# A change to a kernel

A Trainium2 kernel in Tile for eight cores. Each change is traced through the code before it is run; then its result is given, and at the end why.

## The inputs

From the reference program:

~~~python
kernel_name = 'mk_conv_seq_d2_conv_nchw256_r2_9fb0ec'
_drawn_inputs = setup_float32
def setup_float32(seed: int=0):
    np.random.seed(seed)
    _w = jnp.asarray
    def _rec_inputs():
        import jax
        import jax.numpy as jnp
        _gk = jax.random.key(0)
        x = 7.22e-05 + 1 * jax.random.normal(jax.random.fold_in(_gk, 1), (8, 128, 32, 32), jnp.float32)
        return x
    x = _rec_inputs()
    def _L0_conv_setup():
        import jax, jax.numpy as jnp
        import numpy as np
        C = 128
        C_BAR = C // 8
        key = jax.random.key(0)
        ks = jax.random.split(key, 8)
        B, H, W = (8, 32, 32)
        s = lambda fan_in: 1.0 / np.sqrt(fan_in)
        x = jax.random.normal(ks[0], (B, C, H, W), dtype=jnp.float32)
        Wf = jax.random.normal(ks[1], (C_BAR, C), dtype=jnp.float32) * s(C)
        bf = jax.random.normal(ks[2], (C_BAR,), dtype=jnp.float32) * 0.01
        Wg = jax.random.normal(ks[3], (C_BAR, C), dtype=jnp.float32) * s(C)
        bg = jax.random.normal(ks[4], (C_BAR,), dtype=jnp.float32) * 0.01
        Wh = jax.random.normal(ks[5], (C, C), dtype=jnp.float32) * s(C)
        bh = jax.random.normal(ks[6], (C,), dtype=jnp.float32) * 0.01
        gamma = jnp.full((1,), 0.5, dtype=jnp.float32)
        return {'x': x, 'Wf': Wf, 'bf': bf, 'Wg': Wg, 'bg': bg, 'Wh': Wh, 'bh': bh, 'gamma': gamma}
    _L0_conv_all = _L0_conv_setup()
    _L0_conv_in = {k: v for k, v in _L0_conv_all.items() if k in ('Wf', 'bf', 'Wg', 'bg', 'Wh', 'bh', 'gamma')}
    del _L0_conv_all
    def _L1_conv_setup():
        import jax, jax.numpy as jnp
        import numpy as np
        NUM_GROUPS = 32
        NUM_FEATURES = 128
        EPS = 1e-05
        key = jax.random.key(0)
        x = jax.random.normal(key, (32, NUM_FEATURES, 32, 32), dtype=jnp.float32)
        gamma = jnp.ones((NUM_FEATURES,), jnp.float32)
        beta = jnp.zeros((NUM_FEATURES,), jnp.float32)
        return {'x': x, 'gamma': gamma, 'beta': beta}
    _L1_conv_all = _L1_conv_setup()
    _L1_conv_in = {k: v for k, v in _L1_conv_all.items() if k in ('gamma', 'beta')}
    del _L1_conv_all
    return {'x': x, 'L0_conv_Wf': _L0_conv_in['Wf'], 'L0_conv_bf': _L0_conv_in['bf'], 'L0_conv_Wg': _L0_conv_in['Wg'], 'L0_conv_bg': _L0_conv_in['bg'], 'L0_conv_Wh': _L0_conv_in['Wh'], 'L0_conv_bh': _L0_conv_in['bh'], 'L0_conv_gamma': _L0_conv_in['gamma'], 'L1_conv_gamma': _L1_conv_in['gamma'], 'L1_conv_beta': _L1_conv_in['beta']}
def setup_float32(seed=0):
    import zlib
    import numpy as np
    out = dict(_drawn_inputs(seed))
    spreads = {'L1_conv_gamma': (1.0, 0.2), 'L1_conv_beta': (0.0, 0.1)}
    factors = {'L0_conv_bf': 5.102, 'L0_conv_bg': 8.0, 'L0_conv_bh': 3.777}
    for name, (base, spread) in spreads.items():
        noise = np.random.default_rng([zlib.crc32(name.encode()), seed]).standard_normal(out[name].shape)
        drawn = base * np.exp(spread * noise) if base else spread * noise
        out[name] = jnp.asarray(drawn.astype(out[name].dtype))
    for name, factor in factors.items():
        out[name] = (out[name] * factor).astype(out[name].dtype)
    return out
def setup_inputs():
    return {k: jnp.asarray(v).astype(jnp.bfloat16) for k, v in setup_float32(0).items()}
~~~

## The kernel

This version passes the check below.

~~~python
from concourse import mybir
from concourse.masks import make_identity
from concourse.libnrt import ArmIdentity
from concourse.kernels.custom_comms.operand import get_peer_info
F32 = mybir.dt.float32
BF16 = mybir.dt.bfloat16
F16 = mybir.dt.float16
I32 = mybir.dt.int32
U32 = mybir.dt.uint32
U16 = mybir.dt.uint16
ALU = mybir.AluOpType
AF = mybir.ActivationFunctionType
AX = mybir.AxisListType
NB, C, N = 8, 128, 1024
CB = 16
NCH = 8
GROUPS = [list(range(8))]
CHIP_NODE = 128
Z_LO, Z_HI = 1e-25, 1e25
def input_shard_spec():
    return {"x": (("core_a", "core_b", "hbm"), None, None, None)}
def _routes():
    pa = {}
    for k in range(CHIP_NODE):
        arm = ArmIdentity(k, n=CHIP_NODE)
        pa[arm.logical] = arm.pa
    routes = {}
    for src, p in pa.items():
        routes[src] = get_peer_info(p, pa[src - src % 8])
    counts = {
        sum(bin(routes[base + r].peer_dma_mask).count("1") for r in range(1, 8))
        for base in range(0, CHIP_NODE, 8)
    }
    assert len(counts) == 1
    return routes, counts.pop()
def kernel(tc, ins, outs):
    nc = tc.nc
    out = outs[0]
    x = ins["x"][0].rearrange("c h w -> c (h w)")
    outv = out.rearrange("b c h w -> c b (h w)")
    routes, arrivals = _routes()
    with (
        tc.manual_schedule(),
        tc.sbuf_pool(name="const", bufs=1) as cp,
        tc.sbuf_pool(name="work", bufs=1) as wp,
        tc.sbuf_pool(name="p", bufs=4) as pp,
        tc.sbuf_pool(name="small", bufs=3) as sp,
        tc.psum_pool(name="ps_1", bufs=1) as ps1,
    ):
        x_sb = wp.tile([C, N], BF16, name="x_sb")
        wf = cp.tile([CB, C], BF16, name="wf")
        wg = cp.tile([CB, C], BF16, name="wg")
        wh = cp.tile([C, C], BF16, name="wh")
        bf = cp.tile([CB, 1], BF16, name="bf")
        bhB = cp.tile([C, C], BF16, name="bhB")
        gam = cp.tile([C, 1], BF16, name="gam")
        g1 = cp.tile([C, 1], BF16, name="g1")
        b1 = cp.tile([C, 1], BF16, name="b1")
        g1f = cp.tile([C, 1], F32, name="g1f")
        b1f = cp.tile([C, 1], F32, name="b1f")
        warm = cp.tile([C, 512], BF16, name="warm")
        ident = cp.tile([C, C], BF16, name="ident")
        onesf = cp.tile([C, C], F32, name="onesf")
        A = cp.tile([C, C], BF16, name="A")
        bv = cp.tile([C, 1], F32, name="bv")
        whT = cp.tile([C, C], BF16, name="whT")
        gamf = cp.tile([C, 1], F32, name="gamf")
        gbh = cp.tile([C, C], F32, name="gbh")
        ident16 = cp.tile([C, C], F16, name="ident16")
        iota3 = cp.tile([C, 3, C], U16, name="iota3")
        v = wp.tile([C, N], BF16, name="v")
        hT = wp.tile([C, NCH, C], F32, name="hT")
        yT = wp.tile([C, NCH, C + 1], BF16, name="yT")
        y_bf = wp.tile([C, N], BF16, name="y_bf")
        y_all = wp.tile([C, NB, N], BF16, name="y_all")
        cs_all = wp.tile([C, NB, 66], F32, name="cs_all")
        cs = wp.tile([C, 66], F32, name="cs")
        zs = wp.tile([C, NCH], F32, name="zs")
        z2 = wp.tile([C, 2], F32, name="z2")
        nc.vector.memset(warm[:], 0.0)
        nc.gpsimd.dma_start(out=bf[:], in_=ins["L0_conv_bf"][:].unsqueeze(1))
        nc.sync.dma_start(out=wf[:], in_=ins["L0_conv_Wf"][:, :])
        nc.scalar.dma_start(out=wg[:], in_=ins["L0_conv_Wg"][:, :])
        nc.sync.dma_start(out=x_sb[:, 0:512], in_=x[:, 0:512])
        nc.scalar.dma_start(out=x_sb[:, 512:1024], in_=x[:, 512:1024])
        nc.sync.dma_start(out=wh[:], in_=ins["L0_conv_Wh"][:, :])
        nc.sync.dma_start(out=bhB[:], in_=ins["L0_conv_bh"][:].unsqueeze(0).to_broadcast([C, C]))
        nc.scalar.dma_start(out=gam[:], in_=ins["L0_conv_gamma"][:].unsqueeze(0).to_broadcast([C, 1]))
        nc.scalar.preload_act_table_set("natural_log_exp_and_others")
        make_identity(nc, ident[:])
        onesb = cp.tile([C, C], BF16, name="onesb")
        nc.vector.memset(onesb[:], 1.0)
        nc.vector.memset(yT[:, :, C : C + 1], 1.0)
        pid = nc.partition_id()
        def keep_warm(o, n, cols=128):
            for _ in range(n):
                nc.tensor.matmul(o[:, 0:cols], lhsT=warm[:, 0:C], rhs=warm[:, 0:cols], start=True, stop=True)
        with tc.psum_pool(name="ps_st", bufs=1) as st:
            pA = st.tile([C, 512], F32, name="pA")
            pB = st.tile([C, 512], F32, name="pB")
            pV0 = st.tile([C, 512], F32, name="pV0")
            pV1 = st.tile([C, 512], F32, name="pV1")
            keep_warm(pV1, 2, 512)
            keep_warm(pV1, 1)
            nc.tensor.matmul(pA[:, 0:C], lhsT=wf[:], rhs=wg[:], start=True, stop=True)
            nc.tensor.matmul(pB[:, 0:1], lhsT=wg[:], rhs=bf[:], start=True, stop=True)
            nc.vector.tensor_copy(out=A[:], in_=pA[:, 0:C])
            nc.vector.tensor_copy(out=bv[:], in_=pB[:, 0:1])
            keep_warm(pV1, 3)
            nc.tensor.matmul(pV0[:, 0:128], lhsT=A[:], rhs=x_sb[:, 0:128], start=True, stop=True)
            nc.vector.tensor_scalar(out=v[:, 0:128], in0=pV0[:, 0:128], scalar1=bv[:, 0:1], scalar2=None, op0=ALU.add)
            nc.tensor.matmul(pV1[:, 0:384], lhsT=A[:], rhs=x_sb[:, 128:512], start=True, stop=True)
            nc.scalar.activation(v[:, 128:512], pV1[:, 0:384], AF.Identity, bias=bv[:, 0:1])
            pW = st.tile([C, 1024], BF16, name="pA")
            nc.tensor.transpose(pW[:, 0:C], wh[:], ident[:])
            nc.vector.tensor_copy(out=whT[:], in_=pW[:, 0:C])
            s0 = [ps1.tile([C, 512], F32, name=f"hp{h}") for h in range(2)]
            for h in range(2):
                nc.tensor.matmul(s0[h][:], lhsT=v[:, 0:128], rhs=x_sb[:, h * 512 : h * 512 + 512], start=True, stop=True)
            nc.vector.tensor_copy(out=gamf[:], in_=gam[:])
            nc.vector.tensor_scalar(out=gbh[:], in0=bhB[:], scalar1=gamf[:, 0:1], scalar2=None, op0=ALU.mult)
            nc.vector.tensor_copy(out=ident16[:], in_=ident[:])
            nc.vector.memset(onesf[:], 1.0)
        with tc.psum_pool(name="ps_s", bufs=2, reuse_waits="tile") as pss:
            def scores(i):
                s = pss.tile([C, 1024], F32, name="s")
                for h in range(2):
                    sl = slice(h * 512, h * 512 + 512)
                    nc.tensor.matmul(s[:, sl], lhsT=v[:, i * 128 : i * 128 + 128], rhs=x_sb[:, sl], start=True, stop=True)
                return s
            def values(q):
                hp = ps1.tile([C, 4, C], F32, name=f"hp{q}")
                for k in range(4):
                    i = q * 4 + k
                    nc.tensor.matmul(hp[:, k, :], lhsT=x_sb[:, i * 128 : i * 128 + 128], rhs=whT[:], start=(k == 0), stop=(k == 3), skip_group_check=True)
                return hp
            def keep_values(q, hp, lo=0, hi=4):
                n = hi - lo
                nc.vector.scalar_tensor_tensor(out=hT[:, q * 4 + lo : q * 4 + hi, :], in0=hp[:, lo:hi, :], scalar=gamf[:, 0:1], in1=gbh[:].unsqueeze(1).to_broadcast([C, n, C]), op0=ALU.mult, op1=ALU.add)
            def residual(b):
                y = ps1.tile([C, 4, C], F32, name=("yTa", "yTb")[b])
                for k in range(4):
                    j = b * 4 + k
                    nc.tensor.matmul(y[:, k, :], lhsT=x_sb[:, j * 128 : j * 128 + 128], rhs=ident[:], start=(k == 0), stop=False, skip_group_check=True)
                return y
            def probs(i, s, safe):
                P = pp.tile([C, N], BF16, name="P")
                if safe:
                    nm = sp.tile([C, 1], F32, name="nm")
                    nc.vector.tensor_reduce(out=nm[:], in_=s[:], axis=AX.X, op=ALU.max, negate=True)
                    nc.scalar.activation(P[:], s[:], AF.Exp, bias=nm[:, 0:1], accum_out=zs[:, i : i + 1])
                elif isinstance(s, list):
                    for h in range(2):
                        nc.scalar.activation(P[:, h * 512 : h * 512 + 512], s[h][:], AF.Exp, accum_out=z2[:, h : h + 1])
                    nc.vector.tensor_tensor(out=zs[:, i : i + 1], in0=z2[:, 0:1], in1=z2[:, 1:2], op=ALU.add)
                else:
                    nc.scalar.activation(P[:], s[:], AF.Exp, accum_out=zs[:, i : i + 1])
                return P
            def scaled(i):
                rr = sp.tile([C, 1], F32, name="rr")
                nc.vector.reciprocal(rr[:], zs[:, i : i + 1])
                hn = sp.tile([C, C], BF16, name="hn")
                nc.vector.tensor_scalar(out=hn[:], in0=hT[:, i, :], scalar1=rr[:, 0:1], scalar2=None, op0=ALU.mult)
                return hn
            def mix(i, P, hn, ys):
                for j in range(NCH):
                    nc.tensor.matmul(ys[j // 4][:, j % 4, :], lhsT=P[:, j * 128 : j * 128 + 128], rhs=hn[:], start=False, stop=(i == NCH - 1), skip_group_check=True)
            def finish(ys, check=False):
                ysq = wp.tile([C, NCH, C], BF16, name="ysq")
                if check:
                    lo = wp.tile([C, NCH], F32, name="lo")
                    cnt = wp.tile([C, 1], F32, name="cnt")
                    nc.vector.tensor_scalar(out=lo[:], in0=zs[:], scalar1=Z_LO, scalar2=None, op0=ALU.is_ge)
                    nc.vector.scalar_tensor_tensor(out=lo[:], in0=zs[:], scalar=Z_HI, in1=lo[:], op0=ALU.is_le, op1=ALU.mult, accum_out=cnt[:])
                for k in (0, 2):
                    nc.vector.tensor_copy(out=yT[:, k : k + 2, 0:C], in_=ys[0][:, k : k + 2, :])
                    nc.scalar.copy(yT[:, 4 + k : 6 + k, 0:C], ys[1][:, k : k + 2, :])
                for eng, k in ((nc.gpsimd, 0), (nc.vector, 2), (nc.vector, 4)):
                    eng.tensor_tensor(out=ysq[:, k : k + 2, :], in0=yT[:, k : k + 2, 0:C], in1=yT[:, k : k + 2, 0:C], op=ALU.mult)
                nc.scalar.activation(ysq[:, 6:8, :], yT[:, 6:8, 0:C], AF.Square)
                G = pss.tile([C, 1024], F32, name="s")
                sqb = ps1.tile([C, 512], F32, name="hp0")
                for j in (0, 1, 4, 5, 2, 3, 6, 7):
                    nc.tensor.matmul(G[:, 0 : C + 1], lhsT=yT[:, j, 0:C], rhs=yT[:, j, :], start=(j == 0), stop=(j == 7))
                order = (2, 3, 0, 1, 6, 7, 4, 5)
                for j in order:
                    nc.tensor.matmul(sqb[:, 0:C], lhsT=onesb[:], rhs=ysq[:, j, :], start=(j == order[0]), stop=(j == order[-1]), skip_group_check=True)
                    nc.tensor.matmul(sqb[:, C : C + 1], lhsT=ysq[:, j, :], rhs=onesb[:, 0:1], start=False, stop=(j == order[-1]), skip_group_check=True)
                if check:
                    fl = ps1.tile([C, 512], F32, name="hp1")
                    nc.tensor.matmul(fl[0:1, 0:1], lhsT=onesf[:, 0:1], rhs=cnt[:], start=True, stop=True)
                tp = [ps1.tile([C, 1024], BF16, name=n) for n in ("yTa", "yTb")]
                for j in range(NCH):
                    nc.tensor.transpose(tp[j // 4][:, (j % 4) * 128 : (j % 4) * 128 + 128], yT[:, j, 0:C], ident[:])
                r = wp.tile([C, C + 1], F32, name="r")
                st_ = wp.tile([C, 2], F32, name="st_")
                nc.vector.tensor_scalar(out=st_[:, 0:1], in0=G[:, C : C + 1], scalar1=1.0 / 4096.0, scalar2=None, op0=ALU.mult)
                nc.scalar.activation(r[:], sqb[:, 0 : C + 1], AF.Ln)
                nc.vector.tensor_scalar(out=st_[:, 1:2], in0=sqb[:, C : C + 1], scalar1=1.0 / 4096.0, scalar2=1e-5 / 4.0, op0=ALU.mult, op1=ALU.add)
                if check:
                    nc.scalar.copy(flag[:], fl[0:1, 0:1])
                    keep_warm(ps1.tile([C, 512], F32, name="hp1"), 6)
                nc.scalar.activation(r[:], r[:], AF.Exp, scale=-0.5)
                nc.scalar.activation(y_bf[:, 0:512], tp[0][:, 0:512], AF.Copy, scale=g1f[:, 0:1])
                hilo = cs[:, 64:66].bitcast(BF16).rearrange("p (t h) -> p t h", h=2)
                nc.vector.tensor_copy(out=hilo[:, :, 0], in_=st_[:])
                nc.vector.tensor_tensor(out=hilo[:, :, 1], in0=st_[:], in1=hilo[:, :, 0], op=ALU.subtract)
                nc.vector.tensor_scalar(out=r[:], in0=r[:], scalar1=1e12, scalar2=None, op0=ALU.min)
                nc.vector.scalar_tensor_tensor(out=cs[:, 0:64].bitcast(F16), in0=G[:, 0:C], scalar=r[:, C : C + 1], in1=r[:, 0:C], op0=ALU.mult, op1=ALU.mult)
                nc.vector.tensor_scalar(out=y_bf[:, 512:1024], in0=tp[1][:, 0:512], scalar1=g1f[:, 0:1], scalar2=None, op0=ALU.mult)
            Ps = [probs(0, s0, False)]
            s_tiles = {1: scores(1), 2: scores(2)}
            pV2 = ps1.tile([C, 512], F32, name="yTb")
            nc.tensor.matmul(pV2[:], lhsT=A[:], rhs=x_sb[:, 512:1024], start=True, stop=True)
            def keep_v2(lo, hi):
                nc.vector.tensor_scalar(out=v[:, 512 + lo : 512 + hi], in0=pV2[:, lo:hi], scalar1=bv[:, 0:1], scalar2=None, op0=ALU.add)
            hp0 = values(0)
            hp1 = values(1)
            ya = residual(0)
            keep_v2(0, 256)
            keep_values(0, hp0, 0, 2)
            Ps.append(probs(1, s_tiles.pop(1), False))
            hn = scaled(0)
            keep_v2(256, 512)
            hn1 = scaled(1)
            s_tiles[3] = scores(3)
            ys = [ya, residual(1)]
            mix(0, Ps[0], hn, ys)
            hn = hn1
            keep_values(0, hp0, 2, 4)
            keep_values(1, hp1)
            with tc.collective(replica_groups=GROUPS, shared_outs=[cs_all[:], y_all[:]], sems=2) as cc:
                nc.gpsimd.iota(iota3[:], pattern=[[0, 3], [1, C]], base=0, channel_multiplier=0)
                nc.gpsimd.dma_start(out=g1[:], in_=ins["L1_conv_gamma"][:].unsqueeze(1))
                nc.gpsimd.dma_start(out=b1[:], in_=ins["L1_conv_beta"][:].unsqueeze(1))
                nc.gpsimd.tensor_copy(out=g1f[:], in_=g1[:])
                nc.gpsimd.tensor_copy(out=b1f[:], in_=b1[:])
                for i in range(1, NCH):
                    if i + 1 < NCH:
                        Ps.append(probs(i + 1, s_tiles.pop(i + 1), False))
                    if i + 3 < NCH:
                        s_tiles[i + 3] = scores(i + 3)
                    if i > 1:
                        hn = scaled(i)
                    mix(i, Ps[i], hn, ys)
                flag = wp.tile([1, 1], I32, name="flag")
                finish(ys, check=True)
                good = nc.values_load(flag[0:1, 0:1], min_val=0, max_val=C * NCH)
                with tc.If(good < C * NCH):
                    ys = [residual(0), residual(1)]
                    for i in range(NCH):
                        s = scores(i)
                        P = probs(i, s, True)
                        hn = scaled(i)
                        mix(i, P, hn, ys)
                    finish(ys)
                for arm in tc.SwitchCoreId([mybir.EngineType.Pool], n=CHIP_NODE):
                    r = arm.logical % 8
                    to = routes[arm.logical]
                    how = dict(pid=to.peer_pid, routing_id=to.peer_routing_id, dma_engine_mask=to.peer_dma_mask)
                    if r == 0:
                        cc.wait_entry_barrier(synchronizes=[])
                    else:
                        cc.remote_dma(cs_all[:, r, :], cs[:], remote_sem=cc.sems[0], **how)
                        for h in (0, 512):
                            cc.remote_dma(y_all[:, r, h : h + 512], y_bf[:, h : h + 512], remote_sem=cc.sems[1], **how)
                with tc.If(pid == 0):
                    CC = pss.tile([C, 1024], F32, name="s")
                    nc.vector.tensor_copy(out=cs_all[:, 0, 64:66], in_=cs[:, 64:66])
                    nc.tensor.matmul(CC[:, 0:C], lhsT=ident16[:], rhs=cs[:, 0:64].bitcast(F16), start=True, stop=False)
                    wps = ps1.tile([C, 512], F32, name="hp0")
                    keep_warm(wps, 10)
                    cc.wait_inc(cc.sems[0], arrivals, acquire=[cs_all[:, 1:NB, :]])
                    cc.wait_inc(cc.sems[1], 2 * arrivals, acquire=[y_all[:, 1:NB, :]])
                    for b in range(1, NB):
                        nc.tensor.matmul(CC[:, 0:C], lhsT=ident16[:], rhs=cs_all[:, b, 0:64].bitcast(F16), start=False, stop=(b == NB - 1))
                    na = wp.tile([C, C], F32, name="na")
                    nc.vector.tensor_scalar(out=na[:].bitcast(I32), in0=CC[:, 0:C].bitcast(I32), scalar1=-2147483648, scalar2=None, op0=ALU.bitwise_or)
                    m8 = wp.tile([C, 8], F32, name="m8")
                    nc.vector.max(out=m8[:], in_=na[:])
                    ix = wp.tile([C, 8], U16, name="ix")
                    nc.vector.max_index(out=ix[:], in_max=m8[:], in_values=na[:])
                    oh = wp.tile([C, 3, C], BF16, name="oh")
                    nc.vector.tensor_tensor(out=oh[:], in0=iota3[:], in1=ix[:, 1:4].unsqueeze(2).to_broadcast([C, 3, C]), op=ALU.is_equal)
                    MT = pss.tile([C, 1024], F32, name="s")
                    nc.tensor.matmul(MT[:, 0:C], lhsT=ident[:], rhs=ident[:], start=True, stop=False)
                    for k in range(3):
                        nc.tensor.matmul(MT[:, 0:C], lhsT=oh[:, k, :], rhs=ident[:], start=False, stop=(k == 2))
                    MTs = wp.tile([C, C], BF16, name="MTs")
                    nc.vector.tensor_copy(out=MTs[:], in_=MT[:, 0:C])
                    gs = pss.tile([C, 1024], F32, name="s")
                    hl = cs_all[:, :, 64:66].bitcast(BF16).rearrange("p b (t h) -> p t b h", h=2)
                    for h in range(2):
                        nc.tensor.matmul(gs[:, 0:16], lhsT=MTs[:], rhs=hl[:, :, :, h], start=(h == 0), stop=(h == 1))
                    var = wp.tile([C, NB], F32, name="var")
                    nm1 = wp.tile([C, NB], F32, name="nm1")
                    rstd = wp.tile([C, NB], F32, name="rstd")
                    d0 = wp.tile([C, 1], F32, name="d0")
                    d = wp.tile([C, NB], F32, name="d")
                    nc.scalar.activation(var[:], gs[:, 0:8], AF.Square)
                    nc.vector.tensor_tensor(out=var[:], in0=gs[:, 8:16], in1=var[:], op=ALU.subtract)
                    nc.vector.tensor_scalar(out=nm1[:], in0=gs[:, 0:8], scalar1=g1f[:, 0:1], scalar2=-1.0, op0=ALU.mult, op1=ALU.mult)
                    nc.scalar.activation(var[:], var[:], AF.Ln)
                    nc.scalar.activation(rstd[:], var[:], AF.Exp, scale=-0.5)
                    nc.vector.tensor_scalar(out=d0[:], in0=nm1[:, 0:1], scalar1=rstd[:, 0:1], scalar2=b1f[:, 0:1], op0=ALU.mult, op1=ALU.add)
                    nc.gpsimd.tensor_tensor(out=d[:], in0=nm1[:], in1=rstd[:], op=ALU.mult)
                    nc.gpsimd.tensor_scalar(out=d[:], in0=d[:], scalar1=b1f[:, 0:1], scalar2=None, op0=ALU.add)
                    o_sb = wp.tile([C, NB, N], BF16, name="o_sb")
                    pieces = [(0, 0, 512), (0, 512, 1024)] + [(b, 0, N) for b in range(1, NB)]
                    for k, (b, lo_, hi_) in enumerate(pieces):
                        src = y_bf if b == 0 else y_all[:, b, :]
                        dd = d0[:, 0:1] if b == 0 else d[:, b : b + 1]
                        nc.vector.tensor_scalar(out=o_sb[:, b, lo_:hi_], in0=src[:, lo_:hi_], scalar1=rstd[:, b : b + 1], scalar2=dd, op0=ALU.mult, op1=ALU.add)
                        eng = nc.sync if k % 2 == 0 else nc.scalar
                        eng.dma_start(out=outv[:, b, lo_:hi_], in_=o_sb[:, b, lo_:hi_])
~~~

## The check

Each version is built for the chip and then run in the instruction-level simulator with its race detector on. The run must end, and the outputs must be finite and agree with the reference within bounds. A version can fail by a data race, a semaphore race, a deadlock, NaN or inf, wrong values, a read of memory that it has not written, or a refusal by the build. The simulator fills memory that was never written with NaN and refuses most reads of bytes that still belong to an earlier tile. Tile gives a tile its slot at its first write; tiles of one tag take their slots in the order in which the code first writes them, while other ready work may be reordered; a deadlock over slots is found when the kernel is built. The race detector takes semaphore waits and drains, with what follows from them, as order. Queue order serves between TensorE's matmuls and transposes, except in the row-tile case below; on another engine it does not order a compute instruction's write after an earlier compute instruction's read, whatever the distance. It also counts as data races, when nothing orders them, two engines on one PSUM bank and 32-partition quadrant, reads included; two matmuls from different row tiles of one tiling mode into one bank and quadrant; and two Pool instructions in which different Q7 cores both read or both write the same 16 partitions, the cores being counted from each operand's start partition. A wait on an engine's compute instruction covers its earlier compute instructions. Most reads of SBUF or PSUM bytes last written under another tensor's name are refused, padding included.

## Change 1, to the kernel above

~~~diff
--- before.py
+++ after.py
@@ -165,48 +165,54 @@
             def mix(i, P, hn, ys):
                 for j in range(NCH):
                     nc.tensor.matmul(ys[j // 4][:, j % 4, :], lhsT=P[:, j * 128 : j * 128 + 128], rhs=hn[:], start=False, stop=(i == NCH - 1), skip_group_check=True)
-            def finish(ys, check=False):
+            r = wp.tile([C, C + 1], F32, name="r")
+            def moments(ys, G, sqb, check=False):
+                good = None
                 ysq = wp.tile([C, NCH, C], BF16, name="ysq")
                 if check:
                     lo = wp.tile([C, NCH], F32, name="lo")
                     cnt = wp.tile([C, 1], F32, name="cnt")
+                    flag = wp.tile([1, 1], I32, name="flag")
+                    fl = pss.tile([C, 1024], F32, name="s")
                     nc.vector.tensor_scalar(out=lo[:], in0=zs[:], scalar1=Z_LO, scalar2=None, op0=ALU.is_ge)
                     nc.vector.scalar_tensor_tensor(out=lo[:], in0=zs[:], scalar=Z_HI, in1=lo[:], op0=ALU.is_le, op1=ALU.mult, accum_out=cnt[:])
+                    nc.tensor.matmul(fl[0:1, 0:1], lhsT=onesf[:, 0:1], rhs=cnt[:], start=True, stop=True)
+                def square(eng, lo_, hi_):
+                    eng.tensor_tensor(out=ysq[:, lo_:hi_, :], in0=yT[:, lo_:hi_, 0:C], in1=yT[:, lo_:hi_, 0:C], op=ALU.mult)
                 for k in (0, 2):
                     nc.vector.tensor_copy(out=yT[:, k : k + 2, 0:C], in_=ys[0][:, k : k + 2, :])
                     nc.scalar.copy(yT[:, 4 + k : 6 + k, 0:C], ys[1][:, k : k + 2, :])
-                for eng, k in ((nc.gpsimd, 0), (nc.vector, 2), (nc.vector, 4)):
-                    eng.tensor_tensor(out=ysq[:, k : k + 2, :], in0=yT[:, k : k + 2, 0:C], in1=yT[:, k : k + 2, 0:C], op=ALU.mult)
+                square(nc.gpsimd, 0, 1)
+                square(nc.vector, 4, 6)
+                square(nc.vector, 2, 4)
+                square(nc.vector, 1, 2)
+                if check:
+                    nc.scalar.copy(flag[:], fl[0:1, 0:1])
                 nc.scalar.activation(ysq[:, 6:8, :], yT[:, 6:8, 0:C], AF.Square)
-                G = pss.tile([C, 1024], F32, name="s")
-                sqb = ps1.tile([C, 512], F32, name="hp0")
                 for j in (0, 1, 4, 5, 2, 3, 6, 7):
                     nc.tensor.matmul(G[:, 0 : C + 1], lhsT=yT[:, j, 0:C], rhs=yT[:, j, :], start=(j == 0), stop=(j == 7))
-                order = (2, 3, 0, 1, 6, 7, 4, 5)
+                order = (0, 4, 5, 2, 3, 1, 6, 7)
                 for j in order:
                     nc.tensor.matmul(sqb[:, 0:C], lhsT=onesb[:], rhs=ysq[:, j, :], start=(j == order[0]), stop=(j == order[-1]), skip_group_check=True)
                     nc.tensor.matmul(sqb[:, C : C + 1], lhsT=ysq[:, j, :], rhs=onesb[:, 0:1], start=False, stop=(j == order[-1]), skip_group_check=True)
                 if check:
-                    fl = ps1.tile([C, 512], F32, name="hp1")
-                    nc.tensor.matmul(fl[0:1, 0:1], lhsT=onesf[:, 0:1], rhs=cnt[:], start=True, stop=True)
+                    good = nc.values_load(flag[0:1, 0:1], min_val=0, max_val=C * NCH)
+                hilo = cs[:, 64:66].bitcast(BF16)
+                for t, src in ((0, G), (1, sqb)):
+                    if t:
+                        nc.scalar.activation(r[:], sqb[:, 0 : C + 1], AF.Ln)
+                    nc.vector.tensor_scalar(out=hilo[:, 2 * t : 2 * t + 1], in0=src[:, C : C + 1], scalar1=1.0 / 4096.0, scalar2=None, op0=ALU.mult)
+                    nc.vector.scalar_tensor_tensor(out=hilo[:, 2 * t + 1 : 2 * t + 2], in0=src[:, C : C + 1], scalar=1.0 / 4096.0, in1=hilo[:, 2 * t : 2 * t + 1], op0=ALU.mult, op1=ALU.subtract)
+                return good
+            def pack(G):
                 tp = [ps1.tile([C, 1024], BF16, name=n) for n in ("yTa", "yTb")]
                 for j in range(NCH):
                     nc.tensor.transpose(tp[j // 4][:, (j % 4) * 128 : (j % 4) * 128 + 128], yT[:, j, 0:C], ident[:])
-                r = wp.tile([C, C + 1], F32, name="r")
-                st_ = wp.tile([C, 2], F32, name="st_")
-                nc.vector.tensor_scalar(out=st_[:, 0:1], in0=G[:, C : C + 1], scalar1=1.0 / 4096.0, scalar2=None, op0=ALU.mult)
-                nc.scalar.activation(r[:], sqb[:, 0 : C + 1], AF.Ln)
-                nc.vector.tensor_scalar(out=st_[:, 1:2], in0=sqb[:, C : C + 1], scalar1=1.0 / 4096.0, scalar2=1e-5 / 4.0, op0=ALU.mult, op1=ALU.add)
-                if check:
-                    nc.scalar.copy(flag[:], fl[0:1, 0:1])
-                    keep_warm(ps1.tile([C, 512], F32, name="hp1"), 6)
+                keep_warm(pss.tile([C, 1024], F32, name="s"), 6)
                 nc.scalar.activation(r[:], r[:], AF.Exp, scale=-0.5)
-                nc.scalar.activation(y_bf[:, 0:512], tp[0][:, 0:512], AF.Copy, scale=g1f[:, 0:1])
-                hilo = cs[:, 64:66].bitcast(BF16).rearrange("p (t h) -> p t h", h=2)
-                nc.vector.tensor_copy(out=hilo[:, :, 0], in_=st_[:])
-                nc.vector.tensor_tensor(out=hilo[:, :, 1], in0=st_[:], in1=hilo[:, :, 0], op=ALU.subtract)
                 nc.vector.tensor_scalar(out=r[:], in0=r[:], scalar1=1e12, scalar2=None, op0=ALU.min)
                 nc.vector.scalar_tensor_tensor(out=cs[:, 0:64].bitcast(F16), in0=G[:, 0:C], scalar=r[:, C : C + 1], in1=r[:, 0:C], op0=ALU.mult, op1=ALU.mult)
+                nc.scalar.activation(y_bf[:, 0:512], tp[0][:, 0:512], AF.Copy, scale=g1f[:, 0:1])
                 nc.vector.tensor_scalar(out=y_bf[:, 512:1024], in0=tp[1][:, 0:512], scalar1=g1f[:, 0:1], scalar2=None, op0=ALU.mult)
             Ps = [probs(0, s0, False)]
             s_tiles = {1: scores(1), 2: scores(2)}
@@ -243,9 +249,8 @@
                     if i > 1:
                         hn = scaled(i)
                     mix(i, Ps[i], hn, ys)
-                flag = wp.tile([1, 1], I32, name="flag")
-                finish(ys, check=True)
-                good = nc.values_load(flag[0:1, 0:1], min_val=0, max_val=C * NCH)
+                sqb, G = [ps1.tile([C, 512], F32, name=n) for n in ("hp0", "hp1")]
+                good = moments(ys, G, sqb, check=True)
                 with tc.If(good < C * NCH):
                     ys = [residual(0), residual(1)]
                     for i in range(NCH):
@@ -253,7 +258,8 @@
                         P = probs(i, s, True)
                         hn = scaled(i)
                         mix(i, P, hn, ys)
-                    finish(ys)
+                    moments(ys, G, sqb)
+                pack(G)
                 for arm in tc.SwitchCoreId([mybir.EngineType.Pool], n=CHIP_NODE):
                     r = arm.logical % 8
                     to = routes[arm.logical]
@@ -269,7 +275,7 @@
                     nc.vector.tensor_copy(out=cs_all[:, 0, 64:66], in_=cs[:, 64:66])
                     nc.tensor.matmul(CC[:, 0:C], lhsT=ident16[:], rhs=cs[:, 0:64].bitcast(F16), start=True, stop=False)
                     wps = ps1.tile([C, 512], F32, name="hp0")
-                    keep_warm(wps, 10)
+                    keep_warm(wps, 14)
                     cc.wait_inc(cc.sems[0], arrivals, acquire=[cs_all[:, 1:NB, :]])
                     cc.wait_inc(cc.sems[1], 2 * arrivals, acquire=[y_all[:, 1:NB, :]])
                     for b in range(1, NB):
@@ -288,28 +294,31 @@
                         nc.tensor.matmul(MT[:, 0:C], lhsT=oh[:, k, :], rhs=ident[:], start=False, stop=(k == 2))
                     MTs = wp.tile([C, C], BF16, name="MTs")
                     nc.vector.tensor_copy(out=MTs[:], in_=MT[:, 0:C])
+                    hl = cs_all[:, :, 64:66].bitcast(BF16).rearrange("p b (t h) -> p t b h", h=2)
+                    ga = ps1.tile([C, 512], F32, name="hp1")
                     gs = pss.tile([C, 1024], F32, name="s")
-                    hl = cs_all[:, :, 64:66].bitcast(BF16).rearrange("p b (t h) -> p t b h", h=2)
-                    for h in range(2):
-                        nc.tensor.matmul(gs[:, 0:16], lhsT=MTs[:], rhs=hl[:, :, :, h], start=(h == 0), stop=(h == 1))
+                    for t in (ga, gs):
+                        for h in range(2):
+                            nc.tensor.matmul(t[:, 0:16], lhsT=MTs[:], rhs=hl[:, :, :, h], start=(h == 0), stop=(h == 1))
+                    msq = wp.tile([C, NB], F32, name="msq")
                     var = wp.tile([C, NB], F32, name="var")
                     nm1 = wp.tile([C, NB], F32, name="nm1")
                     rstd = wp.tile([C, NB], F32, name="rstd")
-                    d0 = wp.tile([C, 1], F32, name="d0")
+                    yc = wp.tile([C, N], BF16, name="yc")
                     d = wp.tile([C, NB], F32, name="d")
-                    nc.scalar.activation(var[:], gs[:, 0:8], AF.Square)
-                    nc.vector.tensor_tensor(out=var[:], in0=gs[:, 8:16], in1=var[:], op=ALU.subtract)
+                    nc.scalar.activation(msq[:], ga[:, 0:8], AF.Square, scale=1.0)
                     nc.vector.tensor_scalar(out=nm1[:], in0=gs[:, 0:8], scalar1=g1f[:, 0:1], scalar2=-1.0, op0=ALU.mult, op1=ALU.mult)
+                    nc.vector.scalar_tensor_tensor(out=var[:], in0=gs[:, 8:16], scalar=1e-5, in1=msq[:], op0=ALU.add, op1=ALU.subtract)
                     nc.scalar.activation(var[:], var[:], AF.Ln)
                     nc.scalar.activation(rstd[:], var[:], AF.Exp, scale=-0.5)
-                    nc.vector.tensor_scalar(out=d0[:], in0=nm1[:, 0:1], scalar1=rstd[:, 0:1], scalar2=b1f[:, 0:1], op0=ALU.mult, op1=ALU.add)
+                    nc.vector.tensor_scalar(out=yc[:], in0=y_bf[:], scalar1=nm1[:, 0:1], scalar2=None, op0=ALU.add)
                     nc.gpsimd.tensor_tensor(out=d[:], in0=nm1[:], in1=rstd[:], op=ALU.mult)
                     nc.gpsimd.tensor_scalar(out=d[:], in0=d[:], scalar1=b1f[:, 0:1], scalar2=None, op0=ALU.add)
                     o_sb = wp.tile([C, NB, N], BF16, name="o_sb")
                     pieces = [(0, 0, 512), (0, 512, 1024)] + [(b, 0, N) for b in range(1, NB)]
                     for k, (b, lo_, hi_) in enumerate(pieces):
-                        src = y_bf if b == 0 else y_all[:, b, :]
-                        dd = d0[:, 0:1] if b == 0 else d[:, b : b + 1]
+                        src = yc if b == 0 else y_all[:, b, :]
+                        dd = b1f[:, 0:1] if b == 0 else d[:, b : b + 1]
                         nc.vector.tensor_scalar(out=o_sb[:, b, lo_:hi_], in0=src[:, lo_:hi_], scalar1=rstd[:, b : b + 1], scalar2=dd, op0=ALU.mult, op1=ALU.add)
                         eng = nc.sync if k % 2 == 0 else nc.scalar
                         eng.dma_start(out=outv[:, b, lo_:hi_], in_=o_sb[:, b, lo_:hi_])
~~~

### Trace

1. Hunks in order.
   - `finish` splits into `moments` (ysq, lo, cnt, flag, fl, yT, sqb, G, r, `hilo`) and `pack` (tp, r, `cs[:, 0:64]`, y_bf). `r` is now allocated once, outside.
   - fl moves from tag `hp1` to tag `s`. G moves from `s` to `hp1`. sqb stays on `hp0`.
   - The squares become Pool 0:1, Vector 4:6, 2:4, 1:2, ScalarE 6:8, and `order` changes.
   - st_ goes; `hilo` is formed straight from PSUM without the epsilon. The warm tile moves to tag `s`.
   - The call site allocates sqb and G before the If; `pack(G)` runs after it.
   - `keep_warm(wps, 14)` replaces 10.
   - The tail adds `ga` on `hp1`, msq and yc, removes d0, and puts 1e-5 into var.

2. PSUM budget and tags. ps_1 holds hp0, hp1, yTa, yTb at one bank each, four in all. ps_s holds two slots of [C,1024] F32, 4 KiB or two banks each, four more. The total stays eight, and no new tag is introduced.

3. Tag `s` by hand. scores(1) to scores(7) alternate slots 0,1,0,1,0,1,0. fl comes next and takes slot 1, last held by scores(6), whose only reader is probs(6). fl needs `cnt`, which needs zs from all eight probs; all of them are issued earlier and none depends on fl. In the If, scores(0) to scores(7) come and go, each freed by its probs. Then come the warm tile, CC, MT and gs. gs needs the slot of a tile whose reads ended before: CC is read into `na`, ahead of MTs. No holder waits on a later tile, so no slot cycle appears.

4. Tags hp0 and hp1. values(0) and values(1) are last read by `keep_values`, before the loop. G and sqb are first written after mix(7). Could the If body want hp0 or hp1 while G is live? Its calls are residual (yTa, yTb), scores (s), `probs(i, s, True)` (P, nm), scaled, mix and moments on the same G and sqb. None asks for those tags. Later wps takes hp0 after sqb's last read, and ga takes hp1 after pack's read of `G[:, 0:C]`, which feeds cs and hence CC. Closed.

5. Tags yTa and yTb: ys is read by the four copies in moments, then tp is first written in pack. On the repair path, residual(0) and residual(1) are new tiles, fully read inside the If before tp. The tp accessors all lie after the If, so neither branch leaves a held slot.

6. Name `r`: the kernel body also assigns `r = arm.logical % 8`, and moments and pack see `r` as a closure. Is it already an integer when pack runs? Both moments calls and `pack(G)` execute before the SwitchCoreId loop, so `r` is still the [C, C+1] tile. After the loop neither function is called. The order of calls settles it.

7. Coverage of ysq and accumulation flags: Pool writes j=0, Vector 4,5,2,3,1, ScalarE 6,7; all eight have one writer. `order = (0, 4, 5, 2, 3, 1, 6, 7)` visits each once. At j=0 the wide matmul has start=True and clears the bank's bits; column C then has start=False on a clear bit and overwrites. As the Trainium skill's PSUM page says, a flagless matmul overwrites where the bit is clear and adds where it is set, so j=4 through 7 accumulate. G is in another bank, so sqb's start cannot clear it. On the repair path both groups start again with True.

8. The flag: fl[0:1,0:1] is written by one matmul with K=128, then ScalarE copies it to the I32 flag, then `values_load` reads it. The flag copy precedes the load in the code, and Tile derives the wait. `good` is returned to the call site; the unchecked call returns None and nothing uses it.

9. `hilo` is now [C,4] BF16 without the rearrange. t=0 writes columns 0 and 1, t=1 writes columns 2 and 3, which is the (t h) layout that `hl` reads later. The high part is bf16(src/4096); the low part is src/4096 minus it. in0 is PSUM and in1 is SBUF, so only one tensor input is from PSUM, which the skill's PSUM page allows. The outputs are 2-byte SBUF elements at 2-byte offsets.

10. Bank sharing in moments: ScalarE's Ln and Vector's tensor_scalar both read sqb in one bank. Is that a collision? They are accesses to one tile, and Tile serializes same-bank pairs of two engines within a tensor. For t=0 Vector reads G in hp1 while TensorE may write sqb in hp0; the banks differ.

11. pack: r has been written by Ln in full (C+1 columns) before Exp, on either path. cs[:, 0:64] and y_bf are written only here, before the sends, and cs 64:66 in moments. All 66 columns have a writer before `cc.remote_dma`. The warm tile is written but never read, so it holds no slot for a reader.

12. Epsilon: formerly each channel carried 1e-5/4 and the four-member sum gave 1e-5. Now gs[:, 8:16] lacks it and `scalar=1e-5 ... op0=ALU.add` restores the same total, then msq is subtracted. The sign order is (in0 + scalar) − in1, which is right.

13. ga and gs: `for t in (ga, gs)` runs h=0 with start and h=1 with stop for each, on separate banks. ScalarE reads ga while Vector reads gs, so no bank is shared. Their operand `hl` covers b=0, copied locally into `cs_all[:, 0, 64:66]`, and b=1..7 after both wait_inc lines. msq is written before var reads it.

14. Output for b=0: yc = y·g − mean·g, then yc·rstd + b1f. That equals the old y·g·rstd + d0, with one more bf16 rounding of about 2^-9 relative, on an output that is bf16 itself. yc is written over all 1024 columns before both pieces read it. For b≥1 the Pool's d is unchanged; d[:, 0] is simply unused.

15. SBUF growth is yc at 2 KiB and a few small columns; growth is small. The semaphore counts `arrivals` and `2 * arrivals` are untouched, as are the sends that feed them. The extra four warm matmuls write wps, a private bank.

16. Weighing: no step left an open fault. The riskiest new access is G held in hp1 across the If and read by pack; the list of tags in the If body and the single G handle close it. A residual doubt is how the branch merges slot and wait state for tp and r. The forecast is that it passes.

Verdict before the run: it passes the check (chance of passing: 84 in 100).

### Result

The version passed the check.

## Why change 1 passed

A near version read memory that it had not written, or went out of bounds:

~~~text
concourse.bass_interp.WorkerFailure: Worker process crashed during simulation: 1 (exit code 1), 2 (exit code 1), 3 (exit code 1), 4 (exit code 1), 5 (exit code 1), 6 (exit code 1), 7 (exit code 1), 8 (exit code 1)
Worker 1 raised RuntimeError: Attempt to read data for psum tensor s_608 (id: 33) accessed memory that's potentially conflicting with
- s_317 (line 126, id: 19)
(The other workers' errors are in this exception's `raised`, and on stderr.)
~~~

From that version to this one (the hunks that bear on the fault; one other is left out):

~~~diff
--- before.py
+++ after.py
@@ -167,5 +167,5 @@
                     nc.tensor.matmul(ys[j // 4][:, j % 4, :], lhsT=P[:, j * 128 : j * 128 + 128], rhs=hn[:], start=False, stop=(i == NCH - 1), skip_group_check=True)
             r = wp.tile([C, C + 1], F32, name="r")
-            def moments(ys, check=False):
+            def moments(ys, G, sqb, check=False):
                 good = None
                 ysq = wp.tile([C, NCH, C], BF16, name="ysq")
@@ -190,6 +190,4 @@
                     nc.scalar.copy(flag[:], fl[0:1, 0:1])
                 nc.scalar.activation(ysq[:, 6:8, :], yT[:, 6:8, 0:C], AF.Square)
-                G = pss.tile([C, 1024], F32, name="s")
-                sqb = ps1.tile([C, 512], F32, name="hp0")
                 for j in (0, 1, 4, 5, 2, 3, 6, 7):
                     nc.tensor.matmul(G[:, 0 : C + 1], lhsT=yT[:, j, 0:C], rhs=yT[:, j, :], start=(j == 0), stop=(j == 7))
@@ -206,10 +204,10 @@
                     nc.vector.tensor_scalar(out=hilo[:, 2 * t : 2 * t + 1], in0=src[:, C : C + 1], scalar1=1.0 / 4096.0, scalar2=None, op0=ALU.mult)
                     nc.vector.scalar_tensor_tensor(out=hilo[:, 2 * t + 1 : 2 * t + 2], in0=src[:, C : C + 1], scalar=1.0 / 4096.0, in1=hilo[:, 2 * t : 2 * t + 1], op0=ALU.mult, op1=ALU.subtract)
-                return G, good
+                return good
             def pack(G):
                 tp = [ps1.tile([C, 1024], BF16, name=n) for n in ("yTa", "yTb")]
                 for j in range(NCH):
                     nc.tensor.transpose(tp[j // 4][:, (j % 4) * 128 : (j % 4) * 128 + 128], yT[:, j, 0:C], ident[:])
-                keep_warm(ps1.tile([C, 512], F32, name="hp1"), 6)
+                keep_warm(pss.tile([C, 1024], F32, name="s"), 6)
                 nc.scalar.activation(r[:], r[:], AF.Exp, scale=-0.5)
                 nc.vector.tensor_scalar(out=r[:], in0=r[:], scalar1=1e12, scalar2=None, op0=ALU.min)
@@ -252,5 +250,6 @@
                         hn = scaled(i)
                     mix(i, Ps[i], hn, ys)
-                G, good = moments(ys, check=True)
+                sqb, G = [ps1.tile([C, 512], F32, name=n) for n in ("hp0", "hp1")]
+                good = moments(ys, G, sqb, check=True)
                 with tc.If(good < C * NCH):
                     ys = [residual(0), residual(1)]
@@ -260,5 +259,5 @@
                         hn = scaled(i)
                         mix(i, P, hn, ys)
-                    G, _ = moments(ys)
+                    moments(ys, G, sqb)
                 pack(G)
                 for arm in tc.SwitchCoreId([mybir.EngineType.Pool], n=CHIP_NODE):
~~~

The fragile place is `pack(G)`, which stands after `with tc.If(good < C * NCH):` and reads statistics that either path may have produced. Python traces the If body once whatever happens at run time, so a name assigned inside it stays bound to the inner tile.

The near version had `G, _ = moments(ys)` in the If, and `moments` made its own `G = pss.tile([C, 1024], F32, name="s")`. With the branch not taken, `pack` read an inner G that nothing had written. Counting tag `s` there, with `fl` taken as not yet on that tag (its line in the near version is not printed), scores 1 to 7 take slots 0,1,0,1,0,1,0, the first G takes 1, the eight branch scores end on 1, and the inner G takes 0. Slot 0 was then last really written by scores(7). The message fits: a read of s_608 meets bytes of s_317. Line 126 is the `s = pss.tile([C, 1024], F32, name="s")` of `scores`, so s_317 is a scores tile, and s_608 is the inner G because no other `s` tile is read without having been written on that path; the slot numbers alone rest on where `fl` stood.

In the passing version `sqb, G = [ps1.tile([C, 512], F32, name=n) for n in ("hp0", "hp1")]` comes before the If, and both `moments` calls write those same tiles. Nothing in the branch asks for hp0 or hp1, so `pack` reads bytes written under its own name on either path. The deciding rule, from the message, is that the simulator refuses most reads of a tile that meet another tile's bytes. The branch-taken path is not run in the printed results.

On a chip. No chip run of this version is shown, and a pass in the simulator leaves that open.

The trace in hindsight. The forecast was right. Step 4 decided it: it listed the tags the If body asks for and found neither hp0 nor hp1 among them, and step 16 named the single G handle and its read in `pack`. The recounts hold: fl is the eighth `s` tile and takes slot 1 after scores(6), `order` visits all eight j, and four members of 1e-5/4 give 1e-5. The doubt in step 16 about the merged state of `tp` and `r` is settled for the path that ran. No step rested on left-out lines.

To carry over. When code after a runtime If reads a tile that the branch may recompute, check that both paths write the one handle allocated before the If, and that no Python assignment inside the branch rebinds the name to a tile only the branch writes.
